# A change to a kernel

A Trainium2 kernel in raw Bass. Each change is traced through the code before it is run; then its result is given, and at the end why.

## The inputs

From the reference program:

~~~python
kernel_name = 'mk_metaformer_d1_conv_nhwc512_r4_25d84a'
~~~

The reference program's inputs, by name, type and shape:

~~~text
x: float32 [16, 16, 48, 128]
L0_conv_Wq: float32 [128, 128]
L0_conv_Wk: float32 [128, 128]
L0_conv_Wv: float32 [128, 128]
L0_conv_Wo: float32 [128, 128]
L0_conv_rel_pos_bias: float32 [95, 8]
L0_conv_particle_rel_pos_bias: float32 [31, 8]
L0_ffn_Wg: float32 [128, 8]
L0_ffn_W1: float32 [8, 128, 512]
L0_ffn_b1: float32 [8, 512]
L0_ffn_W2: float32 [8, 512, 128]
L0_ffn_b2: float32 [8, 128]
~~~

## The kernel

This version passes the check below. Parts that the changes do not touch are left out, as marked.

~~~python
from contextlib import ExitStack
import concourse.bass as bass
from concourse import mybir
F32 = mybir.dt.float32
F32R = mybir.dt.float32r
BF16 = mybir.dt.bfloat16
I32 = mybir.dt.int32
ALU = mybir.AluOpType
ACT = mybir.ActivationFunctionType
AX = mybir.AxisListType
P = 128
BATCHES, PARTS, TIMES, C = 16, 16, 48, 128
HEADS, HD = 8, 16
TOK = PARTS * TIMES
TPT = P // PARTS
TILES = TOK // P
GH = 4
GROUPS = HEADS // GH
EXPERTS, DFF = 8, 512
FT = DFF // P
UNITS_PER_CHUNK = EXPERTS * FT
CHUNKS = 2
CT = TOK // CHUNKS
HT = TILES // CHUNKS
UNITS = CHUNKS * UNITS_PER_CHUNK
LAG = 4
NHS = 4
QCOLS = 512
ZW = 2688
NEG = -1e30
LN_EPS = (1e-6, 1e-5)
RSQRT_SEED = 1597463007.0
NEWTON = 3
Z_AT = {(0, 0): 0, (1, 0): 512, (2, 0): 896, (4, 1): 1152, (3, 0): 1408, (5, 1): 1536,
        (3, 1): 1664, (2, 1): 1920, (1, 1): 2176, (0, 1): 2432}
def attention_plan():
    def norm(slot, a):
        return [(slot, "norm", a)] + [(slot + n, "root", (a, n)) for n in range(NEWTON)] + [(slot + NEWTON - 1, "scale", a)]
    plan = [(0, "load", 0)] + norm(5, 0) + [(9, "turn", 0), (11, "query", 0), (11, "key", 0), (12, "value", 0)]
    plan += [(12, "stack", (0, hh)) for hh in range(GH)]
    plan += [(16 + 2 * n // 3, "maxima", (0, n // 3, n % 3)) for n in range(12)]
    plan += [(25, "rows", 0)]
    for hh in range(GH):
        plan += [(28, "scores", (0, hh, n)) for n in range(3)] + [(28, "stack", (1, hh))]
    plan += [(29, "mix", (0, 0)), (30, "mix", (0, 1)), (31, "divide", (0, 0)), (32, "divide", (0, 1))]
    plan += [(32 + 2 * n // 3, "maxima", (1, n // 3, n % 3)) for n in range(12)]
    plan += [(41, "rows", 1)]
    plan += [(44, "scores", (1, n // 3, n % 3)) for n in range(12)]
    plan += [(45, "mix", (1, 0)), (46, "mix", (1, 1)), (47, "divide", (1, 0)), (48, "divide", (1, 1)), (50, "project", 0)]
    plan += norm(51, 1) + [(54, "turn", 1), (56, "gate", 0), (57, "weigh", 0), (59, "split", 0), (60, "split", 1)]
    return plan
PLAN = attention_plan()
WIDE_STEPS = ("turn", "query", "key", "value", "maxima", "rows", "scores", "divide", "project", "split")
NARROW_STEPS = ("mix", "gate")
WIDE = {(s, a): n for n, (s, a) in enumerate([(s, a) for _, s, a in PLAN if s in WIDE_STEPS])}
NARROW = {(s, a): n for n, (s, a) in enumerate([(s, a) for _, s, a in PLAN if s in NARROW_STEPS])}
assert len(WIDE) % 2 == 0
WPB = len(WIDE) // 2
NPB = len(NARROW)
VCHAIN = 2 * 4 + 4 + 7
class Round:
    def __init__(self, eng, b):
        self.eng, self.b, self.base = eng, b, {}
    def at(self, per, n):
        if isinstance(self.b, int):
            return per * self.b + n
        if per not in self.base:
            self.base[per] = self.eng.snap(self.b * per)
        return self.base[per] + n
def window(ap, offset, dims):
    return bass.AP(ap.tensor, ap.offset + offset, [list(ap.ap[0])] + [list(d) for d in dims])
def build(nc, x, Wq, Wk, Wv, Wo, time_bias, part_bias, Wg, W1, b1, W2, b2, out):
    with ExitStack() as ctx:
        def sb(name, shape, dt=F32):
            return ctx.enter_context(nc.sbuf_tensor(name, shape, dt))
        def ps(name, shape):
            return ctx.enter_context(nc.psum_tensor(name, shape, F32))
        def sem(name):
            return ctx.enter_context(nc.semaphore(name))
# ... lines 80 to 82 left out
        b1_col = sb("b1_col", [P, EXPERTS * FT])
        b2_row = sb("b2_row", [P, C])
        wqkv = sb("wqkv", [P, 3, C])
        wo_pad = sb("wo_pad", [P, GROUPS, C])
        wg = sb("wg", [P, EXPERTS])
        ident = sb("ident", [P, P])
        spread = sb("spread", [P, P])
        bias_rows = sb("bias_rows", [112, HEADS, TOK], F32R)
        key_hot = sb("key_hot", [112, P], F32R)
        query_table = sb("query_table", [P, HEADS, TOK], BF16)
        xs = sb("xs", [P, TILES, C])
        xn = sb("xn", [P, TILES, C])
        act_t = sb("act_t", [P, TOK])
        halves = sb("halves", [P, 4, TOK])
        mixed = halves[:, 0, :]
        mixed_n = halves[:, 1:3, :]
        val = sb("val", [P, TILES, HEADS, 2 * HD])
        qst = sb("qst", [66, GH, TOK], F32R)
        kst = sb("kst", [66, GH, TOK], F32R)
        z = sb("z", [P, GH, ZW])
        maxes = sb("maxes", [P, GH * TILES])
        max_rows = act_t[0:GH * TILES, 512:TOK].rearrange("p (s t) -> p s t", s=2)
        stats = act_t[:, 0:TILES * 6].rearrange("p (i s) -> p i s", s=6)
        moments = sb("moments", [P, TILES, 2])
        ln_v = sb("ln_v", [P, TILES])
        ln_i = sb("ln_i", [P, TILES], I32)
        ln_y = sb("ln_y", [P, TILES])
        ln_t = sb("ln_t", [P, TILES])
# ... lines 111 to 119 left out
        ratio_b = sb("ratio_b", [P, TOK])
        res = sb("res", [P, TILES, C])
        h0 = sb("h0", [P, 2, CT])
        h1 = sb("h1", [P, 2, CT])
        hsum = sb("hsum", [P, NHS, CT])
        outt = sb("outt", [P, HT, C])
        wide = [ps("wide0", [P, 1024]), ps("wide1", [P, 1024])]
        zps = [ps("zps0", [P, 512]), ps("zps1", [P, 512])]
        acc = ps("acc", [P, 512])
        narrow = ps("narrow", [P, 512])
        w1_stage = z[:, 0, 0:2048], z[:, 1, 0:2048]
        one_hot = z[0:48, 2, 0:128]
        key_hot_stage = z[0:112, 2, 128:256]
        z_flat = z[:, :, :].rearrange("p g c -> p (g c)")
        raw = [halves[:, :, :], z_flat[:, 6656:6656 + GH * TOK].rearrange("p (h t) -> p h t", h=GH)]
        t_stage = z[0:8, 2, 256:256 + 48 * 8]
        p_stage = z[32:48, 2, 256:256 + 16 * 8]
        b2_stage = z[0:8, 2, 768:896]
        twos = z[0:8, 2, 896:1024]
        b1_stage = z[0:32, 2, 1024:1152]
        rel = z_flat[0:48, 9728:9728 + TOK]
        weights_loaded = sem("weights_loaded")
        w1_loaded = sem("w1_loaded")
        pool_set = sem("pool_set")
        vec_set = sem("vec_set")
        raw_ready = sem("raw_ready")
        raw_masked = sem("raw_masked")
        hot_ready = sem("hot_ready")
        rel_ready = sem("rel_ready")
        table_filled = sem("table_filled")
        table_used = sem("table_used")
        setup_filled = sem("setup_filled")
        setup_done = sem("setup_done")
        act_set = sem("act_set")
        vec_met = sem("vec_met")
        pool_met = sem("pool_met")
        x_loaded = sem("x_loaded")
        vec_chain = sem("vec_chain")
        pool_chain = sem("pool_chain")
        ln_seeded = sem("ln_seeded")
        ln_rooted = sem("ln_rooted")
        xn_ready = sem("xn_ready")
        high_ready = sem("high_ready")
        stack_loaded = [sem(f"stack_loaded{n}") for n in range(GH)]
# ... lines 164 to 166 left out
        wide_free = [sem("wide_free0"), sem("wide_free1")]
# ... lines 168 to 172 left out
        res_ready = sem("res_ready")
# ... lines 174 to 176 left out
        h1_ready = sem("h1_ready")
        hsum_ready = sem("hsum_ready")
# ... lines 179 to 182 left out
        def rounds(eng, attention, unit, after):
            first = Round(eng, 0)
            for _, step, a in PLAN:
                attention(first, step, a)
            for m in range(LAG):
                unit(first, m)
            def slots(this, following):
                at = 0
                for k in range(UNITS):
                    while following and at < len(PLAN) and PLAN[at][0] == k:
                        attention(following, PLAN[at][1], PLAN[at][2])
                        at += 1
                    if k + LAG < UNITS:
                        unit(this, k + LAG)
                    elif following:
                        unit(following, k + LAG - UNITS)
                    after(this, k)
                assert not following or at == len(PLAN)
            with eng.Fori(0, BATCHES - 1) as f:
                slots(Round(eng, f), Round(eng, f + 1))
            slots(Round(eng, BATCHES - 1), None)
        def wide_at(r, step, a):
            n = WIDE[step, a]
            return n % 2, r.at(WPB, n // 2), r.at(WPB, n // 2 + 1)
        def taken(r, step, a):
            n = WIDE[step, a]
            return wide_free[n % 2], r.at(WPB, n // 2 + 1)
        @block.sync
        def _(sp):
            for a in range(2):
                for e in range(4):
                    sp.dma_start(z[:, a, e * DFF:(e + 1) * DFF], W1[4 * a + e]).then_inc(w1_loaded, 16)
            n = 0
            for dst, src in ((t_stage.rearrange("p (m h) -> p m h", h=HEADS),
                              bass.AP(time_bias.tensor, time_bias.offset, [[HEADS, TPT], [HEADS, TIMES], [1, HEADS]])),
                             (p_stage.rearrange("p (m h) -> p m h", h=HEADS),
                              bass.AP(part_bias.tensor, part_bias.offset, [[HEADS, PARTS], [HEADS, PARTS], [1, HEADS]])),
                             (b2_stage, b2), (b1_stage, b1.rearrange("e (t p) -> (e t) p", p=P)),
                             (wqkv[:, 0, :], Wq), (wqkv[:, 1, :], Wk), (wqkv[:, 2, :], Wv), (wg[:, :], Wg),
                             (w2[:, :, :], W2.rearrange("e (t p) d -> p (e t) d", p=P))):
                sp.dma_start(dst, src).then_inc(weights_loaded, 16)
                n += 1
            sp.wait_ge(pool_set, 1)
            for h in range(HEADS):
                c = h % GH
                sp.dma_start(wo_pad[32 * c:32 * c + HD, h // GH, :], Wo[h * HD:(h + 1) * HD, :]).then_inc(weights_loaded, 16)
                n += 1
            assert n == WEIGHT_DMAS
            def load_x(r):
                if not (isinstance(r.b, int) and r.b == 0):
                    sp.wait_ge(res_ready, r.at(CHUNKS, 0))
                for tl in range(TPT):
                    sp.dma_start(xs[tl * PARTS:(tl + 1) * PARTS, :, :],
                                 x[r.b].rearrange("n (i t) c -> t n i c", t=TPT)[tl]).then_inc(x_loaded, 16)
            def attention(r, step, a):
                if step == "load":
                    load_x(r)
                elif step == "stack":
                    g, hh = a
                    h = g * GH + hh
                    if g == 0:
                        if hh == 0:
                            sp.wait_ge(*taken(r, "key", 0))
                    else:
                        n = WIDE["scores", (0, hh, 2)]
                        sp.wait_ge(wide_filled[n % 2], r.at(WPB, n // 2 + 1))
                    rows = slice(h * HD, (h + 1) * HD)
                    for n, (q, k) in enumerate(((0, 2), (1, 2), (0, 3), (1, 3))):
                        dst = slice(n * HD, (n + 1) * HD)
                        sp.dma_start(qst[dst, hh, :].bitcast(F32), halves[rows, q, :]).then_inc(stack_loaded[hh], 16)
                        sp.dma_start(kst[dst, hh, :].bitcast(F32), halves[rows, k, :]).then_inc(stack_loaded[hh], 16)
                elif step == "rows":
                    sp.wait_ge(*taken(r, "rows", a))
                    for s in range(2):
                        sp.dma_start(qst[64 + s:65 + s, :, :].bitcast(F32).rearrange("p g (i t) -> p (g i) t", t=P),
                                     max_rows[:, s, :]).then_inc(rows_loaded, 16)
            def after(r, k):
                if k % UNITS_PER_CHUNK == UNITS_PER_CHUNK - 1:
                    c = k // UNITS_PER_CHUNK
                    sp.wait_ge(out_ready, r.at(CHUNKS, c + 1 + 1))
                    for tl in range(TPT):
                        dst = out[r.b].rearrange("n (i t) c -> t n i c", t=TPT)[tl]
                        sp.dma_start(dst[:, c * HT:(c + 1) * HT, :],
                                     outt[tl * PARTS:(tl + 1) * PARTS, :, :]).then_inc(out_stored, 16)
            sp.sem_inc(out_stored, 16)
            rounds(sp, attention, lambda r, m: None, after)
            sp.wait_ge(out_stored, 16 * (TPT * CHUNKS * BATCHES + 1))
        @block.gpsimd
        def _(pool):
            cleared = ((wo_pad[:, :, :], 0.0), (ident[:, :], 0.0), (spread[:, :], 0.0), (one_hot, 0.0), (rel, 0.0),
                       (val[:, :, :, HD:2 * HD], 1.0), (kst[64:66, :, :].bitcast(F32), 1.0), (twos, 2.0),
                       (key_hot_stage, 0.0), (bias_rows[:, :, :].bitcast(F32), 0.0))
            done = 0
            for buf, value in cleared:
                if done:
                    pool.wait_ge(pool_set, done)
                pool.memset(buf, value).then_inc(pool_set, 1)
                done += 1
            times, parts = [[1, TPT], [0, PARTS]], [[0, TPT], [1, PARTS]]
            hots = [(ident[:, :], 0, [[-1, P]]), (spread[:, :], -HD, [[-32, GH], [0, 32]])]
            hots += [(one_hot[0:TPT, :], 1 - TPT, times), (one_hot[32:48, :], 1 - PARTS, parts)]
            times, parts = [[-1, TPT], [0, PARTS]], [[0, TPT], [-1, PARTS]]
            hots += [(key_hot_stage[row:row + TPT, :], 0, times) for row in (0, 64)]
            hots += [(key_hot_stage[row:row + PARTS, :], 0, parts) for row in (32, 96)]
            for buf, base, pattern in hots:
                if len(pattern) == 2:
                    buf = buf.rearrange("p (a b) -> p a b", a=pattern[0][1])
                pool.wait_ge(pool_set, done)
                pool.affine_select(out=buf, in_=buf, compare_op=ALU.not_equal, fill=1.0, base=base,
                                   pattern=pattern, channel_multiplier=1).then_inc(pool_set, 1)
                done += 1
            assert done == POOL_SET
            for g in range(GROUPS):
                pool.wait_ge(raw_ready, 2 * (g + 1))
                v = raw[g][0:TPT, :, :].rearrange("p h (t n) -> p h t n", n=PARTS)
                pool.affine_select(out=v, in_=v, compare_op=ALU.is_ge, fill=NEG, base=0,
                                   pattern=[[0, GH], [1, TIMES], [0, PARTS]], channel_multiplier=-1).then_inc(raw_masked, 1)
            pool.wait_ge(raw_masked, GROUPS)
            pool.wait_ge(table_used, HEADS)
            v = query_table[:, :, TOK - P:TOK].rearrange("p h (t n) -> p h t n", t=TPT)
            pool.affine_select(out=v, in_=v, compare_op=ALU.is_ge, fill=NEG, base=0,
                               pattern=[[0, HEADS], [-PARTS, TPT], [0, PARTS]], channel_multiplier=1).then_inc(setup_done, 1)
            pool.sem_inc(hsum_ready, 2)
            links = 4 * NEWTON - 1
            def attention(r, step, a):
                if step == "root":
                    a, n = a
                    if n == 0:
                        pool.wait_ge(ln_seeded, r.at(2, a + 1))
                    done = [links * a + 4 * n]
                    def link(ins):
                        done[0] += 1
                        ins.then_inc(pool_chain, 1)
                        pool.wait_ge(pool_chain, r.at(2 * links, done[0]))
                    link(pool.tensor_tensor(ln_t[:, :], ln_y[:, :], ln_y[:, :], ALU.mult))
                    link(pool.tensor_tensor(ln_t[:, :], ln_t[:, :], ln_v[:, :], ALU.mult))
                    pool.sem_inc(pool_met, 1)
                    link(pool.tensor_scalar(ln_t[:, :], ln_t[:, :], -0.5, 1.5, ALU.mult, ALU.add))
                    if n < NEWTON - 1:
                        link(pool.tensor_tensor(ln_y[:, :], ln_y[:, :], ln_t[:, :], ALU.mult))
                    else:
                        pool.tensor_tensor(ln_y[:, :], ln_y[:, :], ln_t[:, :], ALU.mult).then_inc(ln_rooted, 1)
            def unit(r, m):
                pool.wait_ge(h1_ready, r.at(UNITS, m + 1))
                pool.wait_ge(hsum_used, r.at(UNITS, m + 1))
                pool.tensor_tensor(hsum[:, m % NHS, :], h0[:, m % 2, :], h1[:, m % 2, :],
                                   ALU.add).then_inc(hsum_ready, 1)
            rounds(pool, attention, unit, lambda r, k: None)
        @block.scalar
        def _(act):
            act.wait_ge(setup_filled, 1)
            act.copy(b1_col[:, :], narrow[:, 0:EXPERTS * FT]).then_inc(act_set, 1)
            act.wait_ge(setup_filled, 2)
            act.copy(b2_row[:, :], acc[:, 0:C]).then_inc(act_set, 1)
            act.sem_inc(h0_ready, 2)
            def attention(r, step, a):
                if step in WIDE_STEPS:
                    s, _, filled = wide_at(r, step, a)
                    w = wide[s]
                if step == "turn":
                    act.wait_ge(wide_filled[s], filled)
                    act.copy(act_t[:, :], w[:, 0:TOK]).then_inc(wide_free[s], 1)
                elif step in ("query", "key"):
                    n, scale = (0, HD ** -0.5) if step == "query" else (2, 1.0)
                    act.wait_ge(wide_filled[s], filled)
                    act.activation(halves[:, n, :].bitcast(F32R), w[:, 0:TOK], ACT.Copy, scale=scale).then_inc(high_ready, 1)
                elif step == "value":
                    act.wait_ge(wide_filled[s], filled)
                    act.copy(val[:, :, :, 0:HD], w[:, 0:TOK].rearrange("p (i h d) -> p i h d", h=HEADS, d=HD)
                             ).then_inc(wide_free[s], 1)
                elif step == "rows":
                    act.wait_ge(wide_filled[s], filled)
                    act.activation(max_rows[:, 0, :].bitcast(F32R), w[0:GH * TILES, 0:P], ACT.Copy,
                                   scale=-1.0).then_inc(rows_high, 1)
                elif step == "scores":
                    g, hh, part = a
                    act.wait_ge(wide_filled[s], filled)
                    if not (g == 0 and isinstance(r.b, int) and r.b == 0) and hh == 0 and part == 0:
                        n = NARROW["mix", (1 - g, 1)]
                        act.wait_ge(narrow_filled, r.at(NPB, n + 1 - (NPB if g == 0 else 0)))
                    z0, z1 = ((0, 896), (896, 1664), (1664, ZW))[part]
                    act.activation(z[:, hh, z0:z1], w[:, 0:z1 - z0], ACT.Exp).then_inc(wide_free[s], 1)
                elif step == "mix":
                    g, qc = a
                    n = NARROW[step, a]
                    cols = QCOLS if qc == 0 else TOK - QCOLS
                    act.wait_ge(narrow_filled, r.at(NPB, n + 1))
                    if g == 0 and qc == 0:
                        for hh in range(GH):
                            act.wait_ge(stack_loaded[hh], r.at(2 * 8 * 16, 2 * 8 * 16))
                    elif g == 1:
                        act.wait_ge(*taken(r, "divide", (0, qc)))
                    act.copy(mixed[:, qc * QCOLS:qc * QCOLS + cols], narrow[:, 0:cols]).then_inc(narrow_free, 1)
                elif step == "gate":
                    act.wait_ge(gate_shifted, r.at(1, 1))
                    act.activation(gate_e[:, :, :], shifted[:, :, :], ACT.Exp).then_inc(gate_exped, 1)
                elif step == "split":
                    act.wait_ge(wide_filled[s], filled)
                    if not (isinstance(r.b, int) and r.b == 0):
                        act.wait_ge(z_filled, r.at(UNITS, (a + 1) * UNITS_PER_CHUNK - UNITS))
                        act.wait_ge(z1_ready, r.at(UNITS, (a + 1) * UNITS_PER_CHUNK - UNITS + 2))
                    act.copy(x0_hi[:, a * CT:(a + 1) * CT], w[:, 0:CT]).then_inc(split_high, 1)
                    act.copy(ratio_b[:, a * CT:(a + 1) * CT], w[:, 512:512 + CT]).then_inc(split_high, 1)
            def unit(r, m):
                j = m % UNITS_PER_CHUNK
                act.wait_ge(hsum_ready, r.at(UNITS, m + 1))
                act.wait_ge(z1_ready, r.at(UNITS, m + 1 + 2))
                act.activation(h0[:, m % 2, :], zps[m % 2][:, 0:CT], ACT.Gelu, bias=b1_col[:, j:j + 1]).then_inc(h0_ready, 1)
                act.activation(h1[:, m % 2, :], h1[:, m % 2, :], ACT.Gelu, bias=b1_col[:, j:j + 1]).then_inc(h1_ready, 1)
            act.wait_ge(act_set, 2)
            rounds(act, attention, unit, lambda r, k: None)
        @block.vector
        def _(vec):
            vec.wait_ge(weights_loaded, 16 * WEIGHT_DMAS)
            vec.wait_ge(pool_set, POOL_SET)
            vec.tensor_copy(key_hot[:, :], key_hot_stage).then_inc(hot_ready, 1)
            for g in range(GROUPS):
                v = raw[g].rearrange("p h (t n) -> p h t n", n=PARTS)
                vec.tensor_copy(v[0:TPT], window(t_stage, (TIMES - 1) * HEADS + g * GH, [[1, GH], [-HEADS, TIMES], [0, PARTS]])
                                ).then_inc(raw_ready, 1)
                vec.tensor_copy(v[32:48], window(p_stage, (PARTS - 1) * HEADS + g * GH, [[1, GH], [0, TIMES], [-HEADS, PARTS]])
                                ).then_inc(raw_ready, 1)
            for g in range(GROUPS):
                vec.wait_ge(raw_masked, g + 1)
                heads = slice(g * GH, (g + 1) * GH)
                for row, n in ((0, TPT), (32, PARTS)):
                    vec.tensor_copy(bias_rows[row:row + n, heads, :], raw[g][row:row + n, :, :]).then_inc(hot_ready, 1)
            vec.wait_ge(hot_ready, 1 + 2 * GROUPS)
            for g in range(GROUPS):
                heads = slice(g * GH, (g + 1) * GH)
                for row, n in ((0, TPT), (32, PARTS)):
                    vec.tensor_tensor(bias_rows[64 + row:64 + row + n, heads, :], raw[g][row:row + n, :, :],
                                      bias_rows[row:row + n, heads, :], ALU.subtract).then_inc(hot_ready, 1)
            for h in range(HEADS):
                if h >= 1:
                    vec.wait_ge(table_filled, h)
                vec.tensor_copy(rel[0:TPT, :].rearrange("p (t n) -> p t n", n=PARTS),
                                window(t_stage, h, [[HEADS, TIMES], [0, PARTS]]))
                vec.tensor_copy(rel[32:48, :].rearrange("p (t n) -> p t n", n=PARTS),
                                window(p_stage, h, [[0, TIMES], [HEADS, PARTS]])).then_inc(rel_ready, 1)
                vec.wait_ge(table_filled, h + 1)
                vec.tensor_copy(query_table[:, h, :], wide[0][:, 0:TOK]).then_inc(table_used, 1)
# ... lines 425 to 436 left out
            def attention(r, step, a):
                def link(ins):
                    chain[0] += 1
                    ins.then_inc(vec_chain, 1)
                    return r.at(VCHAIN, chain[0])
                if step in WIDE_STEPS:
                    s, _, filled = wide_at(r, step, a)
                    w = wide[s]
                if step == "norm":
                    if a == 0:
                        chain[0] = 0
                        vec.wait_ge(x_loaded, r.at(16 * TPT, 16 * TPT))
                    else:
                        vec.wait_ge(*taken(r, "project", 0))
                    for i in range(TILES):
                        ins = vec.bn_stats(stats[:, i, :], xs[:, i, :])
                    done = link(ins)
                    vec.wait_ge(vec_chain, done)
                    vec.sem_inc(vec_met, 1)
                    for i in range(TILES):
                        ins = vec.bn_aggr(moments[:, i, :], stats[:, i, :])
                    vec.wait_ge(vec_chain, link(ins))
                    vec.wait_ge(vec_chain, link(vec.tensor_scalar(ln_v[:, :], moments[:, :, 1], LN_EPS[a], None, ALU.add)))
                    vec.wait_ge(vec_chain, link(vec.tensor_scalar(ln_i[:, :], ln_v[:, :].bitcast(I32), 1, None,
                                                                  ALU.logical_shift_right)))
                    vec.tensor_scalar(ln_y[:, :].bitcast(I32), ln_i[:, :], -1.0, RSQRT_SEED, ALU.mult,
                                      ALU.add).then_inc(ln_seeded, 1)
                elif step == "scale":
                    vec.wait_ge(ln_rooted, r.at(2, a + 1))
                    if a == 0 and not (isinstance(r.b, int) and r.b == 0):
                        n = WIDE["split", 1]
                        vec.wait_ge(wide_filled[n % 2], r.at(WPB, n // 2 + 1 - WPB))
                    for i in range(TILES):
                        ins = vec.tensor_scalar(xn[:, i, :], xs[:, i, :], moments[:, i, 0:1], ln_y[:, i:i + 1],
                                                ALU.subtract, ALU.mult)
                    ins.then_inc(xn_ready, 1)
                elif step in ("query", "key"):
                    n, scale = (0, HD ** -0.5) if step == "query" else (2, 1.0)
                    vec.wait_ge(high_ready, r.at(2, 1 + n // 2))
                    vec.scalar_tensor_tensor(out=halves[:, n + 1, :].bitcast(F32R), in0=w[:, 0:TOK], scalar=scale,
                                             in1=halves[:, n, :], op0=ALU.mult, op1=ALU.subtract).then_inc(wide_free[s], 1)
                elif step == "maxima":
                    g, hh, part = a
# ... lines 480 to 492 left out
                elif step == "divide":
# ... lines 494 to 498 left out
                    done = link(vec.reciprocal(recip[:, 0:cols], w[:, 0:cols]))
                    vec.wait_ge(vec_chain, done)
                    q0 = qc * QCOLS
                    vec.tensor_tensor(mixed_n[:, g, q0:q0 + cols], mixed[:, q0:q0 + cols], recip[:, 0:cols],
                                      ALU.mult).then_inc(wide_free[s], 1)
                elif step == "project":
                    vec.wait_ge(wide_filled[s], filled)
                    vec.tensor_tensor(xs[:, :, :], w[:, 0:TOK].rearrange("p (i c) -> p i c", c=C),
                                      xs[:, :, :], ALU.add).then_inc(wide_free[s], 1)
                elif step == "gate":
                    n = NARROW[step, a]
                    vec.wait_ge(narrow_filled, r.at(NPB, n + 1))
# ... lines 511 to 544 left out
            def residual(r, c):
                ts = slice(c * HT, (c + 1) * HT)
                vec.tensor_tensor(res[:, ts, :], xs[:, ts, :], window(b2_row[:, :], 0, [[0, HT], [1, C]]),
                                  ALU.add).then_inc(res_ready, 1)
            def unit(r, m):
                c = m // UNITS_PER_CHUNK
                vec.wait_ge(z_filled, r.at(UNITS, m + 1))
                vec.wait_ge(hsum_ready, r.at(UNITS, m + 1))
                vec.tensor_tensor(h1[:, m % 2, :], zps[m % 2][:, 0:CT], ratio_b[:, c * CT:(c + 1) * CT],
                                  ALU.mult).then_inc(z1_ready, 1)
            def after(r, k):
                if k % UNITS_PER_CHUNK == UNITS_PER_CHUNK - 1:
                    c = k // UNITS_PER_CHUNK
                    vec.wait_ge(hsum_used, r.at(UNITS, k + 1 + NHS))
                    vec.wait_ge(out_stored, r.at(16 * TPT * CHUNKS, 16 * (TPT * c + 1)))
                    vec.wait_ge(res_ready, r.at(CHUNKS, c + 1))
                    vec.tensor_tensor(outt[:, :, :], acc[:, 0:CT].rearrange("p (i c) -> p i c", c=C),
                                      res[:, c * HT:(c + 1) * HT, :], ALU.add).then_inc(out_ready, 1)
                    if c == 1 and not isinstance(r.b, int):
                        vec.wait_ge(out_ready, r.at(CHUNKS, CHUNKS + 1))
                        residual(r, 1)
            rounds(vec, attention, unit, after)
        @block.tensor
        def _(pe):
# ... lines 569 to 572 left out
            for h in range(HEADS):
# ... lines 574 to 576 left out
                pe.matmul(wide[0][:, 0:512], one_hot, rel[:, 0:512], start=True, stop=True)
                pe.matmul(wide[0][:, 512:TOK], one_hot, rel[:, 512:TOK], start=True, stop=True).then_inc(table_filled, 1)
            pe.wait_ge(act_set, 2)
            pe.wait_ge(table_used, HEADS)
            pe.wait_ge(hot_ready, 1 + 4 * GROUPS)
            pe.wait_ge(vec_set, 4)
            pe.wait_ge(setup_done, 1)
            pe.sem_inc(hsum_used, NHS)
            def attention(r, step, a):
# ... lines 586 to 623 left out
                elif step == "scores":
                    g, hh, part = a
                    if hh == 0 and part == 0:
                        pe.wait_ge(rows_loaded, r.at(2 * 16 * GROUPS, 2 * 16 * (g + 1)))
                    for i, q0, q1, at in (((0, 0, 512, 0), (1, 128, 512, 512)),
                                          ((2, 256, 512, 0), (4, 512, 768, 256), (3, 384, 512, 512), (5, 640, 768, 640)),
                                          ((3, 512, 768, 0), (2, 512, 768, 256), (1, 512, 768, 512), (0, 512, 768, 768)))[part]:
                        pe.matmul(w[:, at:at + q1 - q0], kst[:, hh, i * P:(i + 1) * P], qst[:, hh, q0:q1],
                                  start=True, stop=False)
                        ins = pe.matmul(w[:, at:at + q1 - q0], key_hot[:, :], bias_rows[:, g * GH + hh, q0 - i * P:q1 - i * P],
                                        start=False, stop=True)
                    ins.then_inc(wide_filled[s], 1)
                elif step == "mix":
# ... lines 637 to 676 left out
            def unit(r, m):
                c, j = divmod(m, UNITS_PER_CHUNK)
                e, t = divmod(j, FT)
                if j == 0:
                    pe.wait_ge(*taken(r, "split", c))
                pe.wait_ge(h0_ready, r.at(UNITS, m + 1))
                cols = slice(c * CT, (c + 1) * CT)
                zp = zps[m % 2][:, 0:CT]
                hi, lo = w1_hi[:, e, t * P:(t + 1) * P], w1_lo[:, e, t * P:(t + 1) * P]
                pe.matmul(zp, lo, x0_hi[:, cols], start=True, stop=False)
                pe.matmul(zp, hi, x0_lo[:, cols], start=False, stop=False)
                pe.matmul(zp, hi, x0_hi[:, cols], start=False, stop=True).then_inc(z_filled, 1)
            def after(r, k):
                c, j = divmod(k, UNITS_PER_CHUNK)
                pe.wait_ge(hsum_ready, r.at(UNITS, k + 1 + 2))
                if j == 0:
                    pe.wait_ge(out_ready, r.at(CHUNKS, c + 1))
                for n in range(HT):
                    ins = pe.matmul(acc[:, n * P:(n + 1) * P], hsum[:, k % NHS, n * P:(n + 1) * P], w2[:, j, :],
                                    start=(j == 0 and n == 0), stop=(j == UNITS_PER_CHUNK - 1), skip_group_check=True)
                ins.then_inc(hsum_used, 1)
            rounds(pe, attention, unit, after)
WEIGHT_DMAS = 9 + HEADS
POOL_SET = 18
_INS = ["x", "L0_conv_Wq", "L0_conv_Wk", "L0_conv_Wv", "L0_conv_Wo", "L0_conv_rel_pos_bias",
        "L0_conv_particle_rel_pos_bias", "L0_ffn_Wg", "L0_ffn_W1", "L0_ffn_b1", "L0_ffn_W2", "L0_ffn_b2"]
def kernel(**inputs):
# ... lines 704 to 708 left out
    for name in _INS:
        a = np.ascontiguousarray(inputs[name])
        arrays[f"in_{name}"] = a
        args.append(nc.dram_tensor(f"in_{name}", a.shape, mybir.dt.from_np(a.dtype), kind="ExternalInput").ap())
    args.append(nc.dram_tensor("out_dram", (BATCHES, PARTS, TIMES, C), F32, kind="ExternalOutput").ap())
# ... lines 714 to 717 left out
~~~

## The check

Each version is built for the chip and then run in the instruction-level simulator with its race detector on. The run must end, and the outputs must be finite and agree with the reference within bounds. A version can fail by a data race, a semaphore race, a deadlock, NaN or inf, wrong values, a read of memory that it has not written, or a refusal by the build. The simulator fills memory that was never written with NaN and refuses most reads of bytes that still belong to an earlier tile. The race detector takes semaphore waits and drains, with what follows from them, as order. Queue order serves between TensorE's matmuls and transposes, except in the row-tile case below; on another engine it does not order a compute instruction's write after an earlier compute instruction's read, whatever the distance. It also counts as data races, when nothing orders them, two engines on one PSUM bank and 32-partition quadrant, reads included; two matmuls from different row tiles of one tiling mode into one bank and quadrant; and two Pool instructions in which different Q7 cores both read or both write the same 16 partitions, the cores being counted from each operand's start partition. A wait on an engine's compute instruction covers its earlier compute instructions. Most reads of SBUF or PSUM bytes last written under another tensor's name are refused, padding included.

## Change 1, to the kernel above

~~~diff
--- before.py
+++ after.py
@@ -35,19 +35,20 @@
         (3, 1): 1664, (2, 1): 1920, (1, 1): 2176, (0, 1): 2432}
 def attention_plan():
     def norm(slot, a):
-        return [(slot, "norm", a)] + [(slot + n, "root", (a, n)) for n in range(NEWTON)] + [(slot + NEWTON - 1, "scale", a)]
-    plan = [(0, "load", 0)] + norm(5, 0) + [(9, "turn", 0), (11, "query", 0), (11, "key", 0), (12, "value", 0)]
-    plan += [(12, "stack", (0, hh)) for hh in range(GH)]
-    plan += [(16 + 2 * n // 3, "maxima", (0, n // 3, n % 3)) for n in range(12)]
-    plan += [(25, "rows", 0)]
+        return [(slot, "norm", a), (slot + 1, "root", a), (slot + 1, "scale", a)]
+    plan = norm(0, 0) + [(3, "turn", 0), (5, "query", 0), (5, "key", 0), (6, "value", 0)]
+    plan += [(6, "stack", (0, hh)) for hh in range(GH)]
+    plan += [(12 + 2 * n // 3, "maxima", (0, n // 3, n % 3)) for n in range(12)]
+    plan += [(22, "rows", 0)]
     for hh in range(GH):
-        plan += [(28, "scores", (0, hh, n)) for n in range(3)] + [(28, "stack", (1, hh))]
-    plan += [(29, "mix", (0, 0)), (30, "mix", (0, 1)), (31, "divide", (0, 0)), (32, "divide", (0, 1))]
+        plan += [(25, "scores", (0, hh, n)) for n in range(3)] + [(25, "stack", (1, hh))]
+    plan += [(26, "mix", (0, 0)), (28, "mix", (0, 1)), (28, "divide", (0, 0)), (30, "divide", (0, 1))]
     plan += [(32 + 2 * n // 3, "maxima", (1, n // 3, n % 3)) for n in range(12)]
     plan += [(41, "rows", 1)]
     plan += [(44, "scores", (1, n // 3, n % 3)) for n in range(12)]
     plan += [(45, "mix", (1, 0)), (46, "mix", (1, 1)), (47, "divide", (1, 0)), (48, "divide", (1, 1)), (50, "project", 0)]
-    plan += norm(51, 1) + [(54, "turn", 1), (56, "gate", 0), (57, "weigh", 0), (59, "split", 0), (60, "split", 1)]
+    plan += [(50, "load", 1)] + norm(51, 1)
+    plan += [(54, "turn", 1), (56, "gate", 0), (57, "weigh", 0), (60, "split", 0), (61, "split", 1)]
     return plan
 PLAN = attention_plan()
 WIDE_STEPS = ("turn", "query", "key", "value", "maxima", "rows", "scores", "divide", "project", "split")
@@ -57,7 +58,8 @@
 assert len(WIDE) % 2 == 0
 WPB = len(WIDE) // 2
 NPB = len(NARROW)
-VCHAIN = 2 * 4 + 4 + 7
+VCHAIN = 2 * (5 + 3 * NEWTON) + 4 + 7
+NH1 = 4
 class Round:
     def __init__(self, eng, b):
         self.eng, self.b, self.base = eng, b, {}
@@ -87,9 +89,10 @@
         wg = sb("wg", [P, EXPERTS])
         ident = sb("ident", [P, P])
         spread = sb("spread", [P, P])
-        bias_rows = sb("bias_rows", [112, HEADS, TOK], F32R)
-        key_hot = sb("key_hot", [112, P], F32R)
+        bias_rows = sb("bias_rows", [P, GH, TOK], F32R)
+        key_hot = sb("key_hot", [P, GROUPS, P], F32R)
         query_table = sb("query_table", [P, HEADS, TOK], BF16)
+        x_in = sb("x_in", [P, TILES, C])
         xs = sb("xs", [P, TILES, C])
         xn = sb("xn", [P, TILES, C])
         act_t = sb("act_t", [P, TOK])
@@ -97,8 +100,8 @@
         mixed = halves[:, 0, :]
         mixed_n = halves[:, 1:3, :]
         val = sb("val", [P, TILES, HEADS, 2 * HD])
-        qst = sb("qst", [66, GH, TOK], F32R)
-        kst = sb("kst", [66, GH, TOK], F32R)
+        qst = sb("qst", [P, GH, TOK], F32R)
+        kst = sb("kst", [P, GH, TOK], F32R)
         z = sb("z", [P, GH, ZW])
         maxes = sb("maxes", [P, GH * TILES])
         max_rows = act_t[0:GH * TILES, 512:TOK].rearrange("p (s t) -> p s t", s=2)
@@ -120,7 +123,7 @@
         ratio_b = sb("ratio_b", [P, TOK])
         res = sb("res", [P, TILES, C])
         h0 = sb("h0", [P, 2, CT])
-        h1 = sb("h1", [P, 2, CT])
+        h1 = sb("h1", [P, NH1, CT])
         hsum = sb("hsum", [P, NHS, CT])
         outt = sb("outt", [P, HT, C])
         wide = [ps("wide0", [P, 1024]), ps("wide1", [P, 1024])]
@@ -129,35 +132,33 @@
         narrow = ps("narrow", [P, 512])
         w1_stage = z[:, 0, 0:2048], z[:, 1, 0:2048]
         one_hot = z[0:48, 2, 0:128]
-        key_hot_stage = z[0:112, 2, 128:256]
+        hot_stage = z[0:48, 2, 128:256]
         z_flat = z[:, :, :].rearrange("p g c -> p (g c)")
-        raw = [halves[:, :, :], z_flat[:, 6656:6656 + GH * TOK].rearrange("p (h t) -> p h t", h=GH)]
+        raw = [halves[:, :, :], z_flat[:, 6912:6912 + GH * TOK].rearrange("p (h t) -> p h t", h=GH)]
         t_stage = z[0:8, 2, 256:256 + 48 * 8]
         p_stage = z[32:48, 2, 256:256 + 16 * 8]
         b2_stage = z[0:8, 2, 768:896]
         twos = z[0:8, 2, 896:1024]
         b1_stage = z[0:32, 2, 1024:1152]
-        rel = z_flat[0:48, 9728:9728 + TOK]
+        rel = z_flat[0:48, 9984:9984 + TOK]
         weights_loaded = sem("weights_loaded")
         w1_loaded = sem("w1_loaded")
         pool_set = sem("pool_set")
         vec_set = sem("vec_set")
         raw_ready = sem("raw_ready")
         raw_masked = sem("raw_masked")
-        hot_ready = sem("hot_ready")
         rel_ready = sem("rel_ready")
+        bias_split = sem("bias_split")
+        bias_placed = sem("bias_placed")
         table_filled = sem("table_filled")
         table_used = sem("table_used")
         setup_filled = sem("setup_filled")
         setup_done = sem("setup_done")
         act_set = sem("act_set")
         vec_met = sem("vec_met")
-        pool_met = sem("pool_met")
+        sp_met = sem("sp_met")
         x_loaded = sem("x_loaded")
         vec_chain = sem("vec_chain")
-        pool_chain = sem("pool_chain")
-        ln_seeded = sem("ln_seeded")
-        ln_rooted = sem("ln_rooted")
         xn_ready = sem("xn_ready")
         high_ready = sem("high_ready")
         stack_loaded = [sem(f"stack_loaded{n}") for n in range(GH)]
@@ -228,20 +229,31 @@
                 sp.dma_start(wo_pad[32 * c:32 * c + HD, h // GH, :], Wo[h * HD:(h + 1) * HD, :]).then_inc(weights_loaded, 16)
                 n += 1
             assert n == WEIGHT_DMAS
-            def load_x(r):
-                if not (isinstance(r.b, int) and r.b == 0):
-                    sp.wait_ge(res_ready, r.at(CHUNKS, 0))
+            def load_x(b):
                 for tl in range(TPT):
-                    sp.dma_start(xs[tl * PARTS:(tl + 1) * PARTS, :, :],
-                                 x[r.b].rearrange("n (i t) c -> t n i c", t=TPT)[tl]).then_inc(x_loaded, 16)
+                    sp.dma_start(x_in[tl * PARTS:(tl + 1) * PARTS, :, :],
+                                 x[b].rearrange("n (i t) c -> t n i c", t=TPT)[tl]).then_inc(x_loaded, 16)
+            load_x(0)
+            for g in range(GROUPS):
+                sp.wait_ge(pool_set, POOL_SET)
+                sp.wait_ge(bias_split, 4 * (g + 1))
+                for row, n, half, src in ((0, TPT, qst, 0), (TPT, TPT, kst, 0), (16, PARTS, qst, 32), (32, PARTS, kst, 32)):
+                    to = slice(64 * g + row, 64 * g + row + n)
+                    sp.dma_start(bias_rows[to, :, :].bitcast(F32), half[src:src + n, :, :].bitcast(F32)).then_inc(bias_placed, 16)
+                    sp.dma_start(key_hot[to, g, :].bitcast(F32), hot_stage[src:src + n, :]).then_inc(bias_placed, 16)
             def attention(r, step, a):
                 if step == "load":
-                    load_x(r)
+                    following = (r.b + 1) % BATCHES if isinstance(r.b, int) else sp.snap((r.b + 1) & (BATCHES - 1))
+                    sp.wait_ge(*taken(r, "project", 0))
+                    sp.sem_inc(sp_met, 1)
+                    load_x(following)
                 elif step == "stack":
                     g, hh = a
                     h = g * GH + hh
                     if g == 0:
                         if hh == 0:
+                            if isinstance(r.b, int):
+                                sp.wait_ge(bias_placed, BIAS_DMAS * 16)
                             sp.wait_ge(*taken(r, "key", 0))
                     else:
                         n = WIDE["scores", (0, hh, 2)]
@@ -266,12 +278,14 @@
                                      outt[tl * PARTS:(tl + 1) * PARTS, :, :]).then_inc(out_stored, 16)
             sp.sem_inc(out_stored, 16)
             rounds(sp, attention, lambda r, m: None, after)
+            sp.wait_ge(x_loaded, 16 * TPT * (BATCHES + 1))
             sp.wait_ge(out_stored, 16 * (TPT * CHUNKS * BATCHES + 1))
         @block.gpsimd
         def _(pool):
-            cleared = ((wo_pad[:, :, :], 0.0), (ident[:, :], 0.0), (spread[:, :], 0.0), (one_hot, 0.0), (rel, 0.0),
-                       (val[:, :, :, HD:2 * HD], 1.0), (kst[64:66, :, :].bitcast(F32), 1.0), (twos, 2.0),
-                       (key_hot_stage, 0.0), (bias_rows[:, :, :].bitcast(F32), 0.0))
+            cleared = ((wo_pad[:, :, :], 0.0), (hot_stage, 0.0), (key_hot[:, :, :].bitcast(F32), 0.0), (bias_rows[:, :, :].bitcast(F32), 0.0),
+                       (one_hot, 0.0), (rel, 0.0), (ident[:, :], 0.0), (spread[:, :], 0.0), (twos, 2.0),
+                       (val[:, :, :, HD:2 * HD], 1.0), (qst[64:P, :, :].bitcast(F32), 0.0),
+                       (kst[64:P, :, :].bitcast(F32), 0.0), (kst[64:66, :, :].bitcast(F32), 1.0))
             done = 0
             for buf, value in cleared:
                 if done:
@@ -282,8 +296,7 @@
             hots = [(ident[:, :], 0, [[-1, P]]), (spread[:, :], -HD, [[-32, GH], [0, 32]])]
             hots += [(one_hot[0:TPT, :], 1 - TPT, times), (one_hot[32:48, :], 1 - PARTS, parts)]
             times, parts = [[-1, TPT], [0, PARTS]], [[0, TPT], [-1, PARTS]]
-            hots += [(key_hot_stage[row:row + TPT, :], 0, times) for row in (0, 64)]
-            hots += [(key_hot_stage[row:row + PARTS, :], 0, parts) for row in (32, 96)]
+            hots += [(hot_stage[0:TPT, :], 0, times), (hot_stage[32:48, :], 0, parts)]
             for buf, base, pattern in hots:
                 if len(pattern) == 2:
                     buf = buf.rearrange("p (a b) -> p a b", a=pattern[0][1])
@@ -302,32 +315,13 @@
             v = query_table[:, :, TOK - P:TOK].rearrange("p h (t n) -> p h t n", t=TPT)
             pool.affine_select(out=v, in_=v, compare_op=ALU.is_ge, fill=NEG, base=0,
                                pattern=[[0, HEADS], [-PARTS, TPT], [0, PARTS]], channel_multiplier=1).then_inc(setup_done, 1)
-            pool.sem_inc(hsum_ready, 2)
-            links = 4 * NEWTON - 1
-            def attention(r, step, a):
-                if step == "root":
-                    a, n = a
-                    if n == 0:
-                        pool.wait_ge(ln_seeded, r.at(2, a + 1))
-                    done = [links * a + 4 * n]
-                    def link(ins):
-                        done[0] += 1
-                        ins.then_inc(pool_chain, 1)
-                        pool.wait_ge(pool_chain, r.at(2 * links, done[0]))
-                    link(pool.tensor_tensor(ln_t[:, :], ln_y[:, :], ln_y[:, :], ALU.mult))
-                    link(pool.tensor_tensor(ln_t[:, :], ln_t[:, :], ln_v[:, :], ALU.mult))
-                    pool.sem_inc(pool_met, 1)
-                    link(pool.tensor_scalar(ln_t[:, :], ln_t[:, :], -0.5, 1.5, ALU.mult, ALU.add))
-                    if n < NEWTON - 1:
-                        link(pool.tensor_tensor(ln_y[:, :], ln_y[:, :], ln_t[:, :], ALU.mult))
-                    else:
-                        pool.tensor_tensor(ln_y[:, :], ln_y[:, :], ln_t[:, :], ALU.mult).then_inc(ln_rooted, 1)
+            pool.sem_inc(hsum_ready, NH1)
             def unit(r, m):
                 pool.wait_ge(h1_ready, r.at(UNITS, m + 1))
                 pool.wait_ge(hsum_used, r.at(UNITS, m + 1))
-                pool.tensor_tensor(hsum[:, m % NHS, :], h0[:, m % 2, :], h1[:, m % 2, :],
+                pool.tensor_tensor(hsum[:, m % NHS, :], h0[:, m % 2, :], h1[:, m % NH1, :],
                                    ALU.add).then_inc(hsum_ready, 1)
-            rounds(pool, attention, unit, lambda r, k: None)
+            rounds(pool, lambda r, step, a: None, unit, lambda r, k: None)
         @block.scalar
         def _(act):
             act.wait_ge(setup_filled, 1)
@@ -385,17 +379,16 @@
                     act.copy(ratio_b[:, a * CT:(a + 1) * CT], w[:, 512:512 + CT]).then_inc(split_high, 1)
             def unit(r, m):
                 j = m % UNITS_PER_CHUNK
-                act.wait_ge(hsum_ready, r.at(UNITS, m + 1))
+                act.wait_ge(hsum_ready, r.at(UNITS, m - 1 + NH1))
                 act.wait_ge(z1_ready, r.at(UNITS, m + 1 + 2))
                 act.activation(h0[:, m % 2, :], zps[m % 2][:, 0:CT], ACT.Gelu, bias=b1_col[:, j:j + 1]).then_inc(h0_ready, 1)
-                act.activation(h1[:, m % 2, :], h1[:, m % 2, :], ACT.Gelu, bias=b1_col[:, j:j + 1]).then_inc(h1_ready, 1)
+                act.activation(h1[:, m % NH1, :], h1[:, m % NH1, :], ACT.Gelu, bias=b1_col[:, j:j + 1]).then_inc(h1_ready, 1)
             act.wait_ge(act_set, 2)
             rounds(act, attention, unit, lambda r, k: None)
         @block.vector
         def _(vec):
             vec.wait_ge(weights_loaded, 16 * WEIGHT_DMAS)
             vec.wait_ge(pool_set, POOL_SET)
-            vec.tensor_copy(key_hot[:, :], key_hot_stage).then_inc(hot_ready, 1)
             for g in range(GROUPS):
                 v = raw[g].rearrange("p h (t n) -> p h t n", n=PARTS)
                 vec.tensor_copy(v[0:TPT], window(t_stage, (TIMES - 1) * HEADS + g * GH, [[1, GH], [-HEADS, TIMES], [0, PARTS]])
@@ -404,15 +397,14 @@
                                 ).then_inc(raw_ready, 1)
             for g in range(GROUPS):
                 vec.wait_ge(raw_masked, g + 1)
-                heads = slice(g * GH, (g + 1) * GH)
+                if g:
+                    vec.wait_ge(bias_placed, 16 * BIAS_DMAS // GROUPS)
                 for row, n in ((0, TPT), (32, PARTS)):
-                    vec.tensor_copy(bias_rows[row:row + n, heads, :], raw[g][row:row + n, :, :]).then_inc(hot_ready, 1)
-            vec.wait_ge(hot_ready, 1 + 2 * GROUPS)
-            for g in range(GROUPS):
-                heads = slice(g * GH, (g + 1) * GH)
+                    vec.tensor_copy(qst[row:row + n, :, :], raw[g][row:row + n, :, :]).then_inc(bias_split, 1)
+                vec.wait_ge(bias_split, 4 * g + 2)
                 for row, n in ((0, TPT), (32, PARTS)):
-                    vec.tensor_tensor(bias_rows[64 + row:64 + row + n, heads, :], raw[g][row:row + n, :, :],
-                                      bias_rows[row:row + n, heads, :], ALU.subtract).then_inc(hot_ready, 1)
+                    vec.tensor_tensor(kst[row:row + n, :, :], raw[g][row:row + n, :, :], qst[row:row + n, :, :],
+                                      ALU.subtract).then_inc(bias_split, 1)
             for h in range(HEADS):
                 if h >= 1:
                     vec.wait_ge(table_filled, h)
@@ -442,6 +434,7 @@
                 if step in WIDE_STEPS:
                     s, _, filled = wide_at(r, step, a)
                     w = wide[s]
+                src = x_in if a == 0 else xs
                 if step == "norm":
                     if a == 0:
                         chain[0] = 0
@@ -449,7 +442,7 @@
                     else:
                         vec.wait_ge(*taken(r, "project", 0))
                     for i in range(TILES):
-                        ins = vec.bn_stats(stats[:, i, :], xs[:, i, :])
+                        ins = vec.bn_stats(stats[:, i, :], src[:, i, :])
                     done = link(ins)
                     vec.wait_ge(vec_chain, done)
                     vec.sem_inc(vec_met, 1)
@@ -459,15 +452,22 @@
                     vec.wait_ge(vec_chain, link(vec.tensor_scalar(ln_v[:, :], moments[:, :, 1], LN_EPS[a], None, ALU.add)))
                     vec.wait_ge(vec_chain, link(vec.tensor_scalar(ln_i[:, :], ln_v[:, :].bitcast(I32), 1, None,
                                                                   ALU.logical_shift_right)))
-                    vec.tensor_scalar(ln_y[:, :].bitcast(I32), ln_i[:, :], -1.0, RSQRT_SEED, ALU.mult,
-                                      ALU.add).then_inc(ln_seeded, 1)
+                    link(vec.tensor_scalar(ln_y[:, :].bitcast(I32), ln_i[:, :], -1.0, RSQRT_SEED, ALU.mult, ALU.add))
+                elif step == "root":
+                    for n in range(NEWTON):
+                        vec.wait_ge(vec_chain, r.at(VCHAIN, chain[0]))
+                        vec.wait_ge(vec_chain, link(vec.tensor_tensor(ln_t[:, :], ln_y[:, :], ln_y[:, :], ALU.mult)))
+                        vec.wait_ge(vec_chain, link(vec.scalar_tensor_tensor(out=ln_t[:, :], in0=ln_t[:, :], scalar=-0.5, in1=ln_v[:, :],
+                                                                             op0=ALU.mult, op1=ALU.mult)))
+                        link(vec.scalar_tensor_tensor(out=ln_y[:, :], in0=ln_t[:, :], scalar=1.5, in1=ln_y[:, :],
+                                                      op0=ALU.add, op1=ALU.mult))
                 elif step == "scale":
-                    vec.wait_ge(ln_rooted, r.at(2, a + 1))
+                    vec.wait_ge(vec_chain, r.at(VCHAIN, chain[0]))
                     if a == 0 and not (isinstance(r.b, int) and r.b == 0):
                         n = WIDE["split", 1]
                         vec.wait_ge(wide_filled[n % 2], r.at(WPB, n // 2 + 1 - WPB))
                     for i in range(TILES):
-                        ins = vec.tensor_scalar(xn[:, i, :], xs[:, i, :], moments[:, i, 0:1], ln_y[:, i:i + 1],
+                        ins = vec.tensor_scalar(xn[:, i, :], src[:, i, :], moments[:, i, 0:1], ln_y[:, i:i + 1],
                                                 ALU.subtract, ALU.mult)
                     ins.then_inc(xn_ready, 1)
                 elif step in ("query", "key"):
@@ -504,7 +504,7 @@
                 elif step == "project":
                     vec.wait_ge(wide_filled[s], filled)
                     vec.tensor_tensor(xs[:, :, :], w[:, 0:TOK].rearrange("p (i c) -> p i c", c=C),
-                                      xs[:, :, :], ALU.add).then_inc(wide_free[s], 1)
+                                      x_in[:, :, :], ALU.add).then_inc(wide_free[s], 1)
                 elif step == "gate":
                     n = NARROW[step, a]
                     vec.wait_ge(narrow_filled, r.at(NPB, n + 1))
@@ -550,14 +550,14 @@
                 c = m // UNITS_PER_CHUNK
                 vec.wait_ge(z_filled, r.at(UNITS, m + 1))
                 vec.wait_ge(hsum_ready, r.at(UNITS, m + 1))
-                vec.tensor_tensor(h1[:, m % 2, :], zps[m % 2][:, 0:CT], ratio_b[:, c * CT:(c + 1) * CT],
+                vec.tensor_tensor(h1[:, m % NH1, :], zps[m % 2][:, 0:CT], ratio_b[:, c * CT:(c + 1) * CT],
                                   ALU.mult).then_inc(z1_ready, 1)
             def after(r, k):
                 if k % UNITS_PER_CHUNK == UNITS_PER_CHUNK - 1:
                     c = k // UNITS_PER_CHUNK
                     vec.wait_ge(hsum_used, r.at(UNITS, k + 1 + NHS))
                     vec.wait_ge(out_stored, r.at(16 * TPT * CHUNKS, 16 * (TPT * c + 1)))
-                    vec.wait_ge(res_ready, r.at(CHUNKS, c + 1))
+                    vec.wait_ge(res_ready, r.at(CHUNKS, CHUNKS))
                     vec.tensor_tensor(outt[:, :, :], acc[:, 0:CT].rearrange("p (i c) -> p i c", c=C),
                                       res[:, c * HT:(c + 1) * HT, :], ALU.add).then_inc(out_ready, 1)
                     if c == 1 and not isinstance(r.b, int):
@@ -578,7 +578,7 @@
                 pe.matmul(wide[0][:, 512:TOK], one_hot, rel[:, 512:TOK], start=True, stop=True).then_inc(table_filled, 1)
             pe.wait_ge(act_set, 2)
             pe.wait_ge(table_used, HEADS)
-            pe.wait_ge(hot_ready, 1 + 4 * GROUPS)
+            pe.wait_ge(bias_placed, 16 * BIAS_DMAS)
             pe.wait_ge(vec_set, 4)
             pe.wait_ge(setup_done, 1)
             pe.sem_inc(hsum_used, NHS)
@@ -630,7 +630,7 @@
                                           ((3, 512, 768, 0), (2, 512, 768, 256), (1, 512, 768, 512), (0, 512, 768, 768)))[part]:
                         pe.matmul(w[:, at:at + q1 - q0], kst[:, hh, i * P:(i + 1) * P], qst[:, hh, q0:q1],
                                   start=True, stop=False)
-                        ins = pe.matmul(w[:, at:at + q1 - q0], key_hot[:, :], bias_rows[:, g * GH + hh, q0 - i * P:q1 - i * P],
+                        ins = pe.matmul(w[:, at:at + q1 - q0], key_hot[:, g, :], bias_rows[:, hh, q0 - i * P:q1 - i * P],
                                         start=False, stop=True)
                     ins.then_inc(wide_filled[s], 1)
                 elif step == "mix":
@@ -688,7 +688,7 @@
                 pe.matmul(zp, hi, x0_hi[:, cols], start=False, stop=True).then_inc(z_filled, 1)
             def after(r, k):
                 c, j = divmod(k, UNITS_PER_CHUNK)
-                pe.wait_ge(hsum_ready, r.at(UNITS, k + 1 + 2))
+                pe.wait_ge(hsum_ready, r.at(UNITS, k + 1 + NH1))
                 if j == 0:
                     pe.wait_ge(out_ready, r.at(CHUNKS, c + 1))
                 for n in range(HT):
@@ -697,7 +697,8 @@
                 ins.then_inc(hsum_used, 1)
             rounds(pe, attention, unit, after)
 WEIGHT_DMAS = 9 + HEADS
-POOL_SET = 18
+POOL_SET = 19
+BIAS_DMAS = 8 * GROUPS
 _INS = ["x", "L0_conv_Wq", "L0_conv_Wk", "L0_conv_Wv", "L0_conv_Wo", "L0_conv_rel_pos_bias",
         "L0_conv_particle_rel_pos_bias", "L0_ffn_Wg", "L0_ffn_W1", "L0_ffn_b1", "L0_ffn_W2", "L0_ffn_b2"]
 def kernel(**inputs):
~~~

### Trace

1. Hunks in order.
 - `attention_plan`: norm moves to slots 0–1, root becomes one step, steps move by a few slots, `(50, "load", 1)` follows project, splits go to 60 and 61.
 - `VCHAIN`, `NH1 = 4`: chain total and h1 ring.
 - SBUF: `bias_rows` [P,GH,TOK], `key_hot` [P,GROUPS,P], new `x_in`, `qst`/`kst` to 128 rows, `h1` to 4 slots; `raw[1]` and `rel` moved inside z, `hot_stage` cut to 48 rows there.
 - Semaphores: five removed, `bias_split`, `bias_placed`, `sp_met` added.
 - SP: `load_x` into `x_in`, bias DMAs, waits in load and stack, a closing wait.
 - Pool: new clears and hots, Newton removed, `hsum_ready` seeded with NH1.
 - ACT, Vector, PE: ring indices and waits, Newton on Vector, `src`, project, the `res_ready` wait, `bias_placed`, scores operands.

2. Space per partition: `bias_rows` −12288, `key_hot` +512, `x_in` +3072, `h1` +3072 bytes. The sum shrinks. In z, `raw[1]` is 6912..9984 and `rel` 9984..10752, exactly 4·2688; `b1_stage` ends at 5376+1152 = 6528. No overlap arises.

3. `POOL_SET = 19`: 13 clears plus 2+2+2 hots give 19. SP's `pool_set` ≥ 1 still means `wo_pad`, still first. `kst[64:P]` zero precedes `kst[64:66]` one with a wait between, and both start at partition 64.

4. Do the bias hand-offs count right? For g=0 Vector copies raw to `qst` (split 1, 2), waits `4 * g + 2` = 2, subtracts into `kst` (3, 4). SP waits 4, then issues 4·2 = 8 DMAs, 128 counts. For g=1 Vector waits `16 * BIAS_DMAS // GROUPS` = 16·16/2 = 128 before overwriting `qst`. Group 1's DMAs need split 8, which follows that wait, so no later DMA can fill the count of 128. The cycle is open: SP's first wait needs only g=0 work, and Pool's masking waits on `raw_ready` alone.

5. Are the bias rows right? For g=0 rows 0–7 hold the t high part, 8–15 the t low part, 16–31 and 32–47 the particle high and low; `key_hot[to, g]` takes the matching hot row. Group 1 sits at 64. `key_hot[:, g, :]` is zero on the other group's rows, and the other values, −1e30 included, are finite, so they add zero. Rows 48–63 and 112–127 are cleared. The F32R rounding of the high part is by the copy into `qst`, as before into `bias_rows`; the DMAs carry bitcast F32 on both sides, hence no cast on this queue.

6. Full-height `qst`/`kst` in scores: rows 0–63 come from the stack DMAs, 64–65 from rows DMAs and ones, 66–127 from the Pool zeros. The first stack waits `bias_placed` ≥ 256, so bias DMAs have finished reading. PE also waits 256, which follows SP's `POOL_SET` wait. `halves` is overwritten by query, after PE passed that wait and so after Vector's raw reads. `hot_stage` in z is overwritten by exps on the same chain.

7. Plan order: 0,1,1,3,5,5,6…, maxima 12..19, 22, 25…, 26, 28, 28, 30, 32..39, 41, 44, 45–48, 50, 50, 51, 52, 52, 54, 56, 57, 60, 61. It never decreases, so `at == len(PLAN)` holds. The order of WIDE and NARROW steps is unchanged.

8. `x_in` loads: one before, then r = 0..15, making 17; the end waits 16·8·17. Norm 0 of round b waits 128(b+1): round 0 meets the first load, round 1 the load of round 0, for `(0+1)%16` = 1. In the loop f=14, r.b=15 loads index 0 and nobody reads it. Can the DMA overwrite `x_in` too early? Its readers are bn_stats, scale 0 and project, all on Vector; `taken(r, "project", 0)` covers the last and earlier ones. Whether the register `&` and its bound are accepted by the builder cannot be read off the lines; it remains a small risk.

9. `xs` is now written by project only. Vector's queue does not order this write after residual's earlier reads. With batch f in `slots`, `vec.wait_ge(res_ready, r.at(CHUNKS, CHUNKS))` at k=31 waits 2f+2, which includes residual 1 from the end of the previous loop; project is at slot 50. For f=0 the first round must have given 2: the last round needs 32 = 2 + 15·2, so the count fits. `weigh` itself is left out. No hang, and the write is covered.

10. Newton on Vector: norm has 5 links and root 3·3 = 9, so 14 per norm, matching `5 + 3 * NEWTON`. Arithmetic: t=y·y, t=(−0.5t)·v, y=(t+1.5)·y. Every link is waited before its reader; the seed at root's first wait, the last y at scale's. `moments`, rewritten by the next norm, follows a wait on the bn_stats link, which covers scale's reads. `stats` aliases `act_t`; at slot 0 Vector has passed the gate's `narrow_filled`. Whether split reads `act_t` is partly left out (attention), yet scale 0's xn write also waits split 1 of the prior round.

11. The h1 ring with seed 4. Vector unit m waits m+1, meaning Pool units through m−4 done, the previous reader of `h1[m%4]`. ACT waits m−1+4 = m+3, meaning units through m−2, the previous reader of `h0[m%2]`. PE waits k+5, unit k done. For m=0..3 Vector passes on the seed; m=4 needs unit 0. In round 15, m=63 needs unit 59. All agree.

12. Splits at 60 and 61: unit 0 of the following batch runs at k=60 after split 0, as `taken(r, "split", c)` asks. Split 1 waits `z_filled` for all 64 old units, the last issued at k=59. ACT's unit 0 between the splits needs PE unit 0, which needs split 0 only. No cycle.

13. Weighing: every changed count agrees. The riskiest new access is project's write of `xs` after residual's reads, closed by the `res_ready` wait for 2f+2; next is the `x_in` reload, closed by `taken(r, "project", 0)`. Left-out attention lines and the register mask keep some doubt. The forecast is a pass.

Verdict before the run: it passes the check (chance of passing: 83 in 100).

### Result

The version passed the check.

## Why change 1 passed

A near version failed with a data race:

~~~text
RaceCondition: Single-core race (core 0)
WRITE(wo_pad) without proper synchronization with prior op WRITE(wo_pad) which is Pool instruction #12, but this WRITE is only synchronized with Pool instructions through #5. The current op is SDMA packets on HWDGE queue of SP (qSPDynamicHW) engines 0,1,2,3,4,5,6,7,8,9,10,11,12,13,14,15 (#17 on engine 0).
Prior Instruction I-465 :  PL Memset wait:S[pool_set]>=7 out=[dt.float32@wo_pad_set:[[256, 128], [1, 256]]] mode=Const constant=0  update:S[pool_set]++1
[cut]
~~~

From that version to this one:

~~~diff
--- before.py
+++ after.py
@@ -283,6 +283,6 @@
         @block.gpsimd
         def _(pool):
-            cleared = ((hot_stage, 0.0), (key_hot[:, :, :].bitcast(F32), 0.0), (bias_rows[:, :, :].bitcast(F32), 0.0),
-                       (one_hot, 0.0), (rel, 0.0), (ident[:, :], 0.0), (spread[:, :], 0.0), (wo_pad[:, :, :], 0.0), (twos, 2.0),
+            cleared = ((wo_pad[:, :, :], 0.0), (hot_stage, 0.0), (key_hot[:, :, :].bitcast(F32), 0.0), (bias_rows[:, :, :].bitcast(F32), 0.0),
+                       (one_hot, 0.0), (rel, 0.0), (ident[:, :], 0.0), (spread[:, :], 0.0), (twos, 2.0),
                        (val[:, :, :, HD:2 * HD], 1.0), (qst[64:P, :, :].bitcast(F32), 0.0),
                        (kst[64:P, :, :].bitcast(F32), 0.0), (kst[64:66, :, :].bitcast(F32), 1.0))
~~~

The version holds because `wo_pad` is still the first of the 13 entries of `cleared`. SP waits only `sp.wait_ge(pool_set, 1)` before it loads the `Wo` slices into `wo_pad`. A count of 1 means that the first memset, and no later one, has completed. With `(wo_pad[:, :, :], 0.0)` in front, that memset is the one SP needs, as it was in the kernel before the change.

The near version puts `hot_stage` first and `wo_pad` eighth. Its wait value 1 then vouches for the clearing of `hot_stage`. The message fits: the prior write is a Pool Memset of `wo_pad` with `wait:S[pool_set]>=7`, so seven clears precede it. It is Pool instruction #12, and the SP DMA is ordered only through #5, seven instructions earlier. Nothing orders the late memset before the DMAs, so it may zero loaded weights; that outcome was not run.

The rule comes from the code and the message: the count of a semaphore that only one engine's compute instructions raise, as `pool_set` is, covers the increments it counts, in issue order, and names no buffer. `POOL_SET` at 19 (13 clears and 6 selects) does not help, since this one wait does not use it.

On a chip. No chip run of this version is shown, and a pass in the simulator leaves that open.

The trace in hindsight. The forecast was right. Step 3 decided it: "SP's `pool_set` ≥ 1 still means `wo_pad`, still first", which is exactly what the near version breaks.

Step 10 rested partly on left-out lines. Its "scale 0's xn write also waits split 1" comes after the stats write. A nearer cover is Vector's unit 3, whose `z_filled` wait follows PE's split 1 (slot 61, against k = 63). Step 9 also leaned on an unseen first residual. The pass settles, for the build and simulator, step 8's doubt over the `&` mask and these unseen counts.

To carry over. When a list of clears that share one counting semaphore is reordered, check each wait on a small count against the buffer whose clear now holds that position.
